# A change to a kernel

A Trainium2 kernel in raw Bass. Each change is traced through the code before it is run; then its result is given, and at the end why.

## The inputs

From the reference program:

~~~python
kernel_name = 'mk_xattn_ffn_d1_seqx_r2_7f987c'
~~~

The reference program's inputs, by name, type and shape:

~~~text
x: float32 [8, 512, 512]
ctx_1024: float32 [8, 77, 512]
_lenS2: int32 [8]
L0_xattn_Wq: float32 [512, 512]
L0_xattn_Wk: float32 [512, 512]
L0_xattn_Wv: float32 [512, 512]
L0_xattn_Wo: float32 [512, 512]
L0_ffn_gw1: float32 [128, 512]
L0_ffn_gb1: float32 [128]
L0_ffn_gw2: float32 [8, 128]
L0_ffn_gb2: float32 [8]
L0_ffn_qWm: float32 [512, 512]
L0_ffn_qU: float32 [8, 512, 16]
L0_ffn_qS: float32 [8, 16]
L0_ffn_qV: float32 [8, 16, 512]
L0_ffn_qb: float32 [512]
L0_ffn_kWm: float32 [512, 512]
L0_ffn_kU: float32 [8, 512, 16]
L0_ffn_kS: float32 [8, 16]
L0_ffn_kV: float32 [8, 16, 512]
L0_ffn_kb: float32 [512]
L0_ffn_vWm: float32 [512, 512]
L0_ffn_vU: float32 [8, 512, 16]
L0_ffn_vS: float32 [8, 16]
L0_ffn_vV: float32 [8, 16, 512]
L0_ffn_vb: float32 [512]
L0_ffn_oWm: float32 [512, 512]
L0_ffn_oU: float32 [8, 512, 16]
L0_ffn_oS: float32 [8, 16]
L0_ffn_oV: float32 [8, 16, 512]
L0_ffn_ob: float32 [512]
~~~

## The kernel

This version passes the check below. Parts that the changes do not touch are left out, as marked.

~~~python
from contextlib import ExitStack
import concourse.bass as bass
from concourse import mybir
ALU = mybir.AluOpType
ACT = mybir.ActivationFunctionType
AX = mybir.AxisListType
F32 = mybir.dt.float32
F32R = mybir.dt.float32r
I32 = mybir.dt.int32
U32 = mybir.dt.uint32
P = 128
B, S, D = 8, 512, 512
H, DH = 16, 32
NK = 77
NKP = NK + 1
E, R = 8, 16
DC = D // P
TT = S // P
HJ = H // DC
SCALE = float(DH) ** -0.5
MASKED = -1e20 * float(DH) ** 0.5
EPS = 1e-5
MASK_ROW, SHIFT_ROW = 3 * DH, 3 * DH + 1
# ... lines 24 to 73 stand in the diff
    if name == "load":
        n |= {"x_loaded": 16, "v1_loaded": 16}
    if name == "context":
        n |= {"v1_kept": 16 * B}
# ... lines 78 to 109 stand in the diff
        for key, k in increments(step).items():
            n[key] = n.get(key, 0) + k
    return n
class Count:
    def __init__(self, base, each=None, b=0):
        self.base, self.each, self.b, self.here = base, each or {}, b, {}
    def at(self, name, k=0):
        k += self.here.get(name, 0) + self.base.get(name, 0)
        return self.b * self.each[name] + k if self.each.get(name) else k
    def some(self, name, k=0):
        return self.at(name, k) >= 1 if not self.each else True
# ... lines 121 to 142 left out
def cross_and_mixture_attention(nc, x, ctxT, lens, Wq1, Wk1, Wv1, Wo1, gw1T, gb1, gw2T, gb2,
                                WmT, U, V, SV, qkb, vb, ob, ident, keypos, expert, rowcoef, out, v1_kept_hbm):
    ctx = ExitStack()
    with ctx:
        def sb(name, shape, dt=F32):
            return ctx.enter_context(nc.sbuf_tensor(name, shape, dt))
# ... lines 149 to 163 left out
        ones = sb("ones", [P, P])
# ... lines 165 to 168 left out
        x1 = sb("x1", [P, TT, D])
        kept = sb("kept", [P, TT, D])
        xhat = sb("xhat", [P, TT, D])
        XT = sb("XT", [P, DC, S])
# ... lines 173 to 175 left out
        Wvo = sb("Wvo", [P, DC, D])
        keys1 = sb("keys1", [P, DC, HJ, NKP], F32R)
        k1_hi = sb("k1_hi", [P, DC, NK], F32R)
# ... lines 179 to 185 stand in the diff
        probs = sb("probs", [P, 2 * HJ, S])
        inv_sum = sb("inv_sum", [P, S])
        negmax = sb("negmax", [P, P])
        shift = sb("shift", [HJ * TT, 2, P], F32R)
        bn = sb("bn", [P, TT, 6])
# ... lines 191 to 196 stand in the diff
        logits = sb("logits", [P, E])
        top = sb("top", [P, 8])
# ... lines 199 to 216 left out
        acc = bank("acc", 1)
        den = bank("den", 1)
        names = sorted({k for s in (PROLOGUE, BODY, EPILOGUE) for k in totals(s)})
        sems = {name: sem(name) for name in names}
# ... lines 221 to 223 left out
        consts_made = sem("consts_made")
        mask_step = sem("mask_step")
        def walk(engine, loop, handlers):
            pro, each = totals(PROLOGUE), totals(BODY)
            def segment(steps, count, before):
                banks = Banks(before)
                for step in steps:
                    if step[0] in handlers:
                        handlers[step[0]](count, step, banks)
                    elif bank_uses(step):
                        banks.last = (banks.last + bank_uses(step))[-2:]
                        banks.n += len(bank_uses(step))
                    count.advance(step)
            def row(n):
                return n
            c = Count({})
            c.row, c.ahead = None, row(0)
            segment(PROLOGUE, c, "")
            with loop(0, B - 1) as b:
                c = Count(pro, each, b)
                c.row, c.ahead = b, b + 1
                segment(BODY, c, "**")
            c = Count({k: pro.get(k, 0) + (B - 1) * each.get(k, 0) for k in {**pro, **each}})
            c.row, c.ahead = B - 1, None
            segment(EPILOGUE, c, "**")
# ... lines 249 to 252 left out
        def _(sp):
# ... lines 254 to 264 left out
                    sp.wait_ge(sems["pv_done"], c.at("pv_done"))
                sp.dma_start(x1[:], x[rows(c.ahead, 1)].rearrange("a (t p) d -> p (a t) d", p=P))\
                  .then_inc(sems["x_loaded"], 16)
                if c.row is not None:
                    sp.dma_start(V1[0:NK, :], v1_kept_hbm[rows(c.ahead, 1)].rearrange("a k d -> k (a d)"))\
                      .then_inc(sems["v1_loaded"], 16)
            def context(c, step, banks):
# ... lines 272 to 286 left out
                    sp.wait_ge(sems["dve_evacuated"], c.at("dve_evacuated", 2 * DC + b + 1))
                    sp.dma_start(v1_kept_hbm[b], xhat[0:NK, b % TT, :]).then_inc(sems["v1_kept"], 16)
                sp.wait_ge(sems["v1_kept"], 16 * B)
                sp.dma_start(V1[0:NK, :], v1_kept_hbm[0]).then_inc(sems["v1_loaded"], 16)
            def weff(c, step, banks):
                nxt = (step[1] + 1) % 4
                if step[1] == OP and c.ahead is None:
                    return
                for dc in range(DC):
# ... lines 296 to 301 stand in the diff
                    row = SHIFT_ROW + part
                    sp.dma_start(qs[row:row + 1, step[2] % 2, :, :].rearrange("p j (t n) -> p (j t) n", n=P)
                                 .bitcast(F32), shift[:, part, :].bitcast(F32))\
                      .then_inc(sems["shift_moved"], 16)
            def out2(c, step, banks):
                t = step[1]
# ... lines 308 to 314 stand in the diff
        def _(pool):
            for n, (what, value) in enumerate((
                    (ones[:], 1.0), (minus_half[:], -0.5), (negmax[:], 0.0),
                    (qs[MASK_ROW:MASK_ROW + 1, :, :, :].bitcast(F32), 1.0),
                    (ks[MASK_ROW:ROWS, :, :, :].bitcast(F32), 1.0),
                    (ks[MASK_ROW:MASK_ROW + 1, :, :, :].bitcast(F32), 0.0))):
# ... lines 321 to 327 stand in the diff
                    .then_inc(sems["rstd_ready"], 1)
            def residual(c, step, banks):
                pool.wait_ge(sems["dve_evacuated"], c.at("dve_evacuated"))
                if c.row is None:
                    pool.wait_ge(weights_loaded, 16 * 13)
                else:
                    pool.wait_ge(sems["out_stored"], c.at("out_stored"))
# ... lines 335 to 341 stand in the diff
            def xpose(c, step, banks):
                for t in range(TT):
                    p, _ = banks.next("A", c.at, {"A": 0, "D": 0})
                    act.wait_ge(sems["bank_full"], c.at("bank_full", t + 1))
                    nc.scalar.activation(XT[:, :, t * P:(t + 1) * P],
                                         pj[:, p, :].rearrange("p (c n) -> p c n", c=DC),
                                         ACT.Copy).then_inc(sems["act_evacuated"], 1)
            def exponentials(c, half, job, kt, done):
                keys = P if half == MIX else NK
                side = (kt if half == MIX else job) % 2
                read = kt - 1
                if c.some("pv_done", read):
                    act.wait_ge(sems["pv_done"], c.at("pv_done", read))
                for j in range(HJ):
# ... lines 356 to 366 stand in the diff
                for j in range(HJ):
                    src = pj[j * DH:(j + 1) * DH, p, :]
                    dst = stack[0:DH, slot, j, :]
                    if half == MIX:
                        ins = nc.scalar.activation(dst, src, ACT.Identity,
                                                   bias=qkb_sb[j * DH:(j + 1) * DH, w, job:job + 1])
# ... lines 373 to 387 stand in the diff
                    act.wait_ge(weights_loaded, 16 * 13)
                act.wait_ge(sems["bank_full"], c.at("bank_full", 1))
                nc.scalar.activation(hidden[:], pj[:, p, 0:1], ACT.Relu, bias=gb1_sb[:], scale=1.0 / S)\
                    .then_inc(sems["act_evacuated"], 1)
# ... lines 392 to 405 stand in the diff
            for b in range(B):
                nc.vector.tensor_scalar(valid[:, b, :], keypos_sb[:], lens_f[:, b:b + 1], None, ALU.is_lt)\
                    .then_inc(mask_step, 1)
            dve.wait_ge(mask_step, B + 1)
# ... lines 410 to 413 left out
            def context(c, step, banks):
# ... lines 415 to 419 left out
                        dve.wait_ge(sems["bank_full"], n)
# ... lines 421 to 424 left out
                            .then_inc(sems["dve_evacuated"], 1)
# ... lines 426 to 428 left out
                    dve.wait_ge(sems["bank_full"], n)
# ... lines 430 to 432 left out
                        .then_inc(sems["dve_evacuated"], 1)
            def keys1_stack(c, step, banks):
# ... lines 435 to 440 left out
                    dve.wait_ge(sems["dve_evacuated"], c.at("dve_evacuated"))
                else:
                    dve.wait_ge(sems["pv_done"], c.at("pv_done", -1))
# ... lines 444 to 456 left out
                for j in range(HJ):
                    then(nc.vector.tensor_copy(keys1[DH:2 * DH, :, j, 0:NK],
                                               k1_lo[j * DH:(j + 1) * DH].bitcast(F32)))
                for half in range(3):
                    a, b = ((0, 2), (2, 3), (3, 4))[half]
# ... lines 462 to 478 stand in the diff
                dve.wait_ge(sems["bank_full"], c.at("bank_full"))
                if c.row is None and step[0] == "ln1":
                    dve.wait_ge(sems["v1_kept"], 16 * B)
# ... lines 482 to 509 stand in the diff
                for j in range(HJ):
                    dve.wait_ge(sems["hi_done"], c.at("hi_done", j + 1))
# ... lines 512 to 516 left out
                        .then_inc(sems["dve_evacuated" if j == HJ - 1 else "lo_step"], 1)
            def shift_parts(c, step, banks):
                p, _ = banks.next("D", c.at, {"A": 0, "D": 0})
                dve.wait_ge(sems["bank_full"], c.at("bank_full", 1))
                if c.some("shift_moved"):
                    dve.wait_ge(sems["shift_moved"], c.at("shift_moved"))
                nc.vector.tensor_copy(shift[:, 0, :], pj[0:HJ * TT, p, 0:P]).then_inc(sems["shift_hi"], 1)
# ... lines 524 to 542 stand in the diff
                    .then_inc(sems["vs_ready"], 1)
            def weff(c, step, banks):
# ... lines 545 to 548 left out
                for dc in range(DC):
                    b, _ = banks.next("D", c.at, {"A": 0, "D": 0})
                    dve.wait_ge(sems[f"wm_loaded{dc}"], c.at(f"wm_loaded{dc}", 16))
                    dve.wait_ge(sems["bank_full"], c.at("bank_full", dc + 1))
                    nc.vector.tensor_tensor(dst[:, dc, :], pj[:, b, :], wm_ring[:, dc, :], ALU.add)\
                        .then_inc(sems["dve_evacuated"], 1)
# ... lines 555 to 561 stand in the diff
            def out1(c, step, banks):
                for t in range(TT):
                    p, _ = banks.next("D", c.at, {"A": 0, "D": 0})
# ... lines 565 to 570 stand in the diff
                dve.wait_ge(sems["residual_kept"], c.at("residual_kept"))
                dve.wait_ge(sems["bank_full"], c.at("bank_full", 1))
# ... lines 573 to 580 stand in the diff
                nc.vector.tensor_scalar(hiddenB[:], ones[:], hidden[:, 0:1], None, ALU.mult)\
                    .then_inc(sems["gate_step"], 1)
            def gate_top(c, step, banks):
                p, _ = banks.next("D", c.at, {"A": 0, "D": 0})
# ... lines 585 to 588 left out
                    ins.then_inc(sems["gate_step"], 1)
                    wait = settle if n == 1 else dve.wait_ge
                    wait(sems["gate_step"], c.at("gate_step", n))
                dve.wait_ge(sems["bank_full"], c.at("bank_full", 1))
                nc.vector.tensor_tensor(logits[:], pj[:, p, 0:E], gb2_sb[:], ALU.add)\
                    .then_inc(sems["dve_evacuated"], 1)
                settle(sems["dve_evacuated"], c.at("dve_evacuated", 1))
# ... lines 596 to 604 left out
                step_done(nc.vector.tensor_tensor(g[:, 7:9], sel[:], g[:, 5:7], ALU.mult))
                step_done(nc.vector.tensor_tensor(g[:, 9:10], g[:, 7:8], g[:, 8:9], ALU.add))
# ... lines 607 to 614 stand in the diff
            pe.wait_ge(consts_loaded, 64)
            pe.wait_ge(consts_made, 6)
# ... lines 617 to 621 left out
            def context(c, step, banks):
# ... lines 623 to 631 left out
                        mm.then_inc(sems["bank_full"], 1)
                for b in range(B):
                    p = take(c, banks, "D", used)
                    for dc in range(DC):
                        mm = nc.tensor.matmul(pj[0:NK, p, :], ctxT_sb[:, dc, b * NK:(b + 1) * NK],
                                              Wv1_sb[:, dc, :], start=(dc == 0), stop=(dc == DC - 1))
                    mm.then_inc(sems["bank_full"], 1)
            def xpose(c, step, banks):
                used = {"A": 0, "D": 0}
                for t in range(TT):
                    p = take(c, banks, "A", used)
                    pe.wait_ge(sems["xhat_ready"], c.at("xhat_ready", t + 1 - TT))
                    for dc in range(DC):
# ... lines 645 to 665 stand in the diff
                    else:
                        for j in range(HJ):
                            mm = nc.tensor.matmul(sc[:, n % 2, j * NKP:(j + 1) * NKP],
                                                  qs[0:MASK_ROW + 1, slot, j, n * P:(n + 1) * P],
                                                  keys1[0:MASK_ROW + 1, job, j, :], start=True, stop=True)
                        mm.then_inc(sems["scores_full"], 1)
            def scores_transposed(c, half, job, kt, j, done):
                slot = job % 2
                if kt == 0 and j == 0:
                    pe.wait_ge(sems["shift_moved"], c.at("shift_moved"))
                if c.some("exp_done", done - 1):
                    pe.wait_ge(sems["exp_done"], c.at("exp_done", done - 1))
                keys = P if half == MIX else NK
                lhsT = (ks[0:ROWS, slot, j, kt * P:(kt + 1) * P] if half == MIX
# ... lines 680 to 748 stand in the diff
                pe.wait_ge(sems["vs_ready"], c.at("vs_ready"))
                for dc in range(DC):
                    b = take(c, banks, "D", used)
                    nc.tensor.matmul(pj[:, b, :], vs[:, p % 2, dc * P:(dc + 1) * P], U_sb[:, p, :],
                                     start=True, stop=True).then_inc(sems["bank_full"], 1)
            def vproj(c, step, banks):
                used = {"A": 0, "D": 0}
                pe.wait_ge(sems["act_evacuated"], c.at("act_evacuated"))
                pe.wait_ge(sems["dve_evacuated"], c.at("dve_evacuated"))
                for t in range(TT):
                    p = take(c, banks, "D", used)
                    for dc in range(DC):
# ... lines 761 to 767 stand in the diff
                for dc in range(DC):
                    mm = nc.tensor.matmul(pj[:, p, :], srcT[:, dc, t * P:(t + 1) * P], W[:, dc, :],
                                          start=(dc == 0), stop=(dc == DC - 1))
                mm.then_inc(sems["bank_full"], 1)
            def out1(c, step, banks):
                used = {"A": 0, "D": 0}
                pe.wait_ge(sems["normed"], c.at("normed"))
# ... lines 775 to 782 stand in the diff
                pe.wait_ge(sems["gate_step"], c.at("gate_step"))
                for dc in range(DC):
                    mm = nc.tensor.matmul(pj[:, p, 0:1], gw1T_sb[:, dc, :], pooled[:, dc:dc + 1],
                                          start=(dc == 0), stop=(dc == DC - 1))
                mm.then_inc(sems["bank_full"], 1)
            def gate_top(c, step, banks):
                p = take(c, banks, "D", {"A": 0, "D": 0})
# ... lines 790 to 797 stand in the diff
    import numpy as np
    import concourse.bacc as bacc
    from concourse.bass_utils import run_bass_kernel_spmd
    w = {k.removeprefix("L0_ffn_"): np.asarray(v) for k, v in ffn.items()}
    at = np.arange(P)
# ... lines 803 to 833 left out
~~~

## The check

Each version is built for the chip and then run in the instruction-level simulator with its race detector on. The run must end, and the outputs must be finite and agree with the reference within bounds. A version can fail by a data race, a semaphore race, a deadlock, NaN or inf, wrong values, a read of memory that it has not written, or a refusal by the build. The simulator fills memory that was never written with NaN and refuses most reads of bytes that still belong to an earlier tile.

## Change 1, to the kernel above

~~~diff
--- before.py
+++ after.py
@@ -24,50 +24,44 @@
 ROWS = SHIFT_ROW + 2
 QP, KP, VP, OP = range(4)
 CROSS, MIX = 0, 1
+def mix_cycle(job, then, project):
+    return ([("attend", MIX, job, then), ("shift", *then), project[0], ("finish", MIX, job)] + project[1:])
+def cross_cycles():
+    steps = []
+    for job in range(DC):
+        steps.append(("attend", CROSS, job, None))
+        if job + 2 < DC:
+            steps.append(("proj", CROSS, job + 2, 0, None))
+        if job + 1 < DC:
+            steps += [("scores", CROSS, job + 1), ("shift", CROSS, job + 1), ("finish", CROSS, job)]
+    return steps
+MIX_START = [("weff", QP), ("weff", KP), ("proj", MIX, 0, 0, None), ("proj", MIX, 0, 1, None), ("load",),
+             ("weff", VP), ("vproj", (MIX, 0)), ("shift", MIX, 0), ("proj", MIX, 1, 0, None), ("ln1",),
+             ("proj", MIX, 1, 1, (MIX, 0)),
+             *mix_cycle(0, (MIX, 1), [("proj", MIX, 2, 0, None), ("proj", MIX, 2, 1, (MIX, 1))]),
+             *mix_cycle(1, (MIX, 2), [("proj", MIX, 3, 0, None), ("proj", MIX, 3, 1, (MIX, 2))])]
+SECOND_HALF = [("out1",), ("ln2",), ("out2", 1), ("xpose",), ("pooled",), ("out2", 2),
+               ("gate_hidden",), ("gate_top",), ("out2", 3), ("residual",)]
+PROLOGUE = ([("load",), ("context",), ("ln1",), ("keys1",), ("xpose",), ("proj", CROSS, 0, 0, None),
+             ("proj", CROSS, 1, 0, None), ("scores", CROSS, 0), ("shift", CROSS, 0)] + cross_cycles()
+            + [("finish", CROSS, 3)] + [step for step in SECOND_HALF if step[0] != "out2"])
+BODY = (MIX_START
+        + mix_cycle(2, (MIX, 3), [("xpose",), ("proj", CROSS, 0, 0, (MIX, 3)), ("keys1",)])
+        + mix_cycle(3, (CROSS, 0), [("proj", CROSS, 1, 0, None)])
+        + cross_cycles() + [("finish", CROSS, 3), ("weff", OP), ("out2", 0)] + SECOND_HALF)
+EPILOGUE = ([step for step in MIX_START if step[0] not in ("load", "ln1")]
+            + mix_cycle(2, (MIX, 3), [("weff", OP), ("first", MIX, 3)])
+            + [("attend", MIX, 3, None), ("finish", MIX, 3)] + [("out2", t) for t in range(TT)])
+BANK_USES = {"context": "D" * (2 * DC + B), "xpose": "A" * TT, "weff": "D" * DC, "vproj": "D" * TT,
+             "shift": "D", "out1": "D" * TT, "out2": "D", "gate_hidden": "A", "gate_top": "D", "proj": "D"}
 def score_tiles(half):
     return TT if half == CROSS else TT * HJ
-def scores_fill(half, job):
-    return ("scores", half, job, 0, score_tiles(half)) if half is not None else None
-def between(half, job, after):
-    steps = [("shift", half, job), ("norm",)]
-    if after is not None and after[0] == MIX:
-        steps += [("proj", *after, 0, None), ("proj", *after, 1, ("scoresT", half, job) if half == MIX else None)]
-    elif after is not None:
-        steps += [("proj", *after, 0, None)]
-    return steps
-def attend(half, job, then):
-    early = half == MIX and 1 <= job <= 2
-    return [("attend", half, job, early, scores_fill(*then))]
-CROSS_START = [("proj", CROSS, 0, 0, None), ("proj", CROSS, 1, 0, None),
-               ("only", scores_fill(CROSS, 0)), ("shift", CROSS, 0)]
-CROSS_REST = [
-    *attend(CROSS, 0, (CROSS, 1)), *between(CROSS, 1, (CROSS, 2)),
-    *attend(CROSS, 1, (CROSS, 2)), *between(CROSS, 2, (CROSS, 3)),
-    *attend(CROSS, 2, (CROSS, 3)), ("shift", CROSS, 3), ("norm",)]
-MIX_START = [("weff", QP), ("weff", KP), ("proj", MIX, 0, 0, None), ("proj", MIX, 0, 1, None), ("weff", VP),
-             ("vproj", ("scores", MIX, 0, 0, 12)), ("proj", MIX, 1, 0, ("scores", MIX, 0, 12, 16)),
-             ("shift", MIX, 0), ("proj", MIX, 1, 1, None),
-             *attend(MIX, 0, (MIX, 1)), *between(MIX, 1, (MIX, 2))]
-PROLOGUE = ([("load",), ("context",), ("ln1",), ("keys1",), ("xpose",)] + CROSS_START + CROSS_REST
-            + attend(CROSS, 3, (None, None))
-            + [("norm",), ("out1",), ("ln2",), ("xpose",), ("pooled",), ("gate_hidden",), ("gate_top",),
-               ("residual",)])
-BODY = (MIX_START + [("load",)]
-        + attend(MIX, 1, (MIX, 2)) + between(MIX, 2, (MIX, 3)) + [("ln1",), ("keys1",)]
-        + attend(MIX, 2, (MIX, 3)) + [("shift", MIX, 3), ("norm",), ("xpose",), ("proj", CROSS, 0, 0, None)]
-        + attend(MIX, 3, (CROSS, 0)) + [("shift", CROSS, 0), ("norm",), ("proj", CROSS, 1, 0, None)]
-        + CROSS_REST + [("weff", OP)] + attend(CROSS, 3, (None, None))
-        + [("norm",), ("out2", 0), ("out1",), ("ln2",), ("out2", 1), ("xpose",), ("pooled",), ("out2", 2),
-           ("gate_hidden",), ("gate_top",), ("out2", 3), ("residual",)])
-EPILOGUE = (MIX_START + attend(MIX, 1, (MIX, 2)) + between(MIX, 2, (MIX, 3)) + attend(MIX, 2, (MIX, 3))
-            + [("shift", MIX, 3), ("norm",), ("weff", OP)] + attend(MIX, 3, (None, None)) + [("norm",)]
-            + [("out2", t) for t in range(TT)])
-BANK_USES = {"context": "D" * (2 * DC + B), "xpose": "A" * TT, "weff": "D" * DC, "vproj": "D" * TT,
-             "shift": "D", "out1": "D" * TT, "out2": "D", "gate_hidden": "A", "gate_top": "D"}
+def scores_within(step):
+    return {"scores": step[1:], "vproj": step[-1], "attend": step[-1]}.get(step[0])
+def early_within(step):
+    return step[4] if step[0] == "proj" else step[1:] if step[0] == "first" else None
 def bank_uses(step):
-    return "D" if step[0] == "proj" else BANK_USES.get(step[0], "")
-def fill_of(step):
-    return step[-1] if isinstance(step[-1], tuple) else None
+    return BANK_USES.get(step[0], "")
 def increments(step):
     name, uses = step[0], bank_uses(step)
     n = {"bank_full": len(uses), "act_evacuated": uses.count("A"), "dve_evacuated": uses.count("D")}
@@ -78,32 +72,41 @@
     if name == "keys1":
         n |= {"keys1_step": 6 + 2 * HJ}
     if name in ("ln1", "ln2"):
-        n |= {"ln_step": 2 * TT + 1, "rstd_ready": 1, "xhat_ready": TT}
+        n |= {"ln_step": TT + 1 + TT * (name == "ln1"), "rstd_ready": 1, "xhat_ready": TT}
+    if name == "out1":
+        n |= {"ln_step": TT}
     if name == "proj":
-        n |= {"hi_done": HJ, "dup_done": 1, "lo_step": HJ - 1}
-    if name == "norm":
-        n |= {"sum_inverted": 1, "normed": 1}
-    fill = fill_of(step)
-    if fill and fill[0] == "scores":
-        n |= {"scores_full": fill[4] - fill[3], "rowmax_done": fill[4] - fill[3]}
-    if fill and fill[0] == "scoresT":
+        slot = step[2] % 2
+        n |= {"hi_done": HJ, "lo_step": HJ - 1}
+        n |= {f"q_dup{slot}": 16} if step[3] == 0 else {f"k_dup{slot}_01": 16, f"k_dup{slot}_23": 16}
+    if scores_within(step):
+        tiles = score_tiles(scores_within(step)[0])
+        n |= {"scores_full": tiles, "rowmax_done": tiles}
+    if early_within(step):
         n |= {"scoresT_full": HJ, "exp_done": HJ}
     if name == "shift":
         n |= {"shift_hi": 1, "shift_moved": 32}
     if name == "attend":
-        keys = S // P if step[1] == MIX else 1
-        n |= {"scoresT_full": HJ * (keys - step[3]), "exp_done": HJ * (keys - step[3]), "pv_done": keys}
+        keys, done = (TT - 1, TT - 1) if step[1] == MIX else (1, 0)
+        n |= {"scoresT_full": HJ * keys, "exp_done": HJ * keys, "pv_done": done}
+    if name == "finish":
+        n |= {"pv_done": 1, "copied": 2, "sum_inverted": 1, "normed": 1}
     if name == "weff":
         n |= {f"wm_loaded{dc}": 16 for dc in range(DC)} | {"vs_ready": int(step[1] != OP)}
     if name == "gate_top":
         n |= {"vs_ready": 1, "gate_step": 11, "gate_exp": 1}
-    if name in ("gate_hidden", "pooled"):
+    if name == "gate_hidden":
         n |= {"gate_step": 1}
+    if name == "pooled":
+        n |= {"gate_step": TT + 1}
     if name == "residual":
         n |= {"residual_kept": TT}
     if name == "out2":
         n |= {"out_stored": 16}
     return n
+def scores_by(place):
+    places = TT * DC - 1
+    return min(TT * HJ, -(-TT * HJ * place // places))
 def totals(steps):
     n = {}
     for step in steps:
@@ -179,7 +182,7 @@
         k1_lo = sb("k1_lo", [P, DC, NK], F32R)
         V1 = sb("V1", [P, D])
         V2 = sb("V2", [P, TT, D])
-        ctx1T = sb("ctx1T", [P, DC, S])
+        ctx1T = xhat
         ctx2T = sb("ctx2T", [P, DC, S])
         qs = sb("qs", [P, 2, HJ, S], F32R)
         ks = sb("ks", [P, 2, HJ, S], F32R)
@@ -191,6 +194,7 @@
         meanvar = sb("meanvar", [P, TT, 2])
         vareps = sb("vareps", [P, TT])
         rstd = sb("rstd", [P, TT])
+        tile_sums = sb("tile_sums", [P, DC, TT])
         pooled = sb("pooled", [P, DC])
         hidden = sb("hidden", [P, 1])
         hiddenB = sb("hiddenB", [P, P])
@@ -296,6 +300,19 @@
                     sp.wait_ge(sems["dve_evacuated"], c.at("dve_evacuated", dc + 1))
                     sp.dma_start(wm_ring[:, dc, :], WmT[nxt, dc * P:(dc + 1) * P, :])\
                       .then_inc(sems[f"wm_loaded{dc}"], 16)
+            def duplicate(c, step, banks):
+                _, half, job, w, _ = step
+                slot = job % 2
+                if w == 0:
+                    sp.wait_ge(sems["hi_done"], c.at("hi_done", HJ))
+                    sp.dma_start(qs[DH:2 * DH, slot, :, :].bitcast(F32), qs[0:DH, slot, :, :].bitcast(F32))\
+                      .then_inc(sems[f"q_dup{slot}"], 16)
+                    return
+                for j in (0, 2):
+                    sp.wait_ge(sems["hi_done"], c.at("hi_done", j + 2))
+                    sp.dma_start(ks[2 * DH:3 * DH, slot, j:j + 2, :].bitcast(F32),
+                                 ks[0:DH, slot, j:j + 2, :].bitcast(F32))\
+                      .then_inc(sems[f"k_dup{slot}_{j}{j + 1}"], 16)
             def move_shift(c, step, banks):
                 sp.wait_ge(sems["dve_evacuated"], c.at("dve_evacuated", 1))
                 for part in range(2):
@@ -308,7 +325,7 @@
                 sp.wait_ge(sems["dve_evacuated"], c.at("dve_evacuated", 1))
                 sp.dma_start(out[rows(c.row, 1), t * P:(t + 1) * P, :].rearrange("a p d -> p (a d)"),
                              kept[:, t, :]).then_inc(sems["out_stored"], 16)
-            walk(sp, sp.Fori, {"load": load, "context": context, "weff": weff, "shift": move_shift,
+            walk(sp, sp.Fori, {"load": load, "context": context, "weff": weff, "proj": duplicate, "shift": move_shift,
                                "out2": out2})
             sp.wait_ge(sems["out_stored"], 16 * B * TT)
         @block.gpsimd
@@ -321,7 +338,7 @@
                 nc.gpsimd.memset(what, value).then_inc(consts_made, 1)
                 pool.wait_ge(consts_made, n + 1)
             def inverse_deviation(c, step, banks):
-                pool.wait_ge(sems["ln_step"], c.at("ln_step", 2 * TT + 1))
+                pool.wait_ge(sems["ln_step"], c.at("ln_step", TT + 1 + TT * (step[0] == "ln1")))
                 if c.row is not None or step[0] == "ln2":
                     pool.wait_ge(sems["xhat_ready"], c.at("xhat_ready"))
                 nc.gpsimd.tensor_tensor(rstd[:], vareps[:], minus_half[:], ALU.pow)\
@@ -335,7 +352,13 @@
                 for t in range(TT):
                     nc.gpsimd.tensor_tensor(kept[:, t, :], x1[:, t, :], ob_sb[:], ALU.add)\
                         .then_inc(sems["residual_kept"], 1)
-            walk(pool, pool.Fori, {"ln1": inverse_deviation, "ln2": inverse_deviation,
+            def divide(c, step, banks):
+                _, half, job = step
+                out_ = (ctx1T, ctx2T)[half][:, job, :]
+                pool.wait_ge(sems["copied"], c.at("copied", 2))
+                pool.wait_ge(sems["sum_inverted"], c.at("sum_inverted", 1))
+                nc.gpsimd.tensor_tensor(out_, out_, inv_sum[:], ALU.mult).then_inc(sems["normed"], 1)
+            walk(pool, pool.Fori, {"finish": divide, "ln1": inverse_deviation, "ln2": inverse_deviation,
                                    "residual": residual})
         @block.scalar
         def _(act):
@@ -356,11 +379,13 @@
                     act.wait_ge(sems["scoresT_full"], c.at("scoresT_full", done + j + 1))
                     nc.scalar.activation(probs[0:keys, side * HJ + j, :], scT[0:keys, j % 2, :],
                                          ACT.Exp, scale=SCALE).then_inc(sems["exp_done"], 1)
+            def first(c, step, banks):
+                exponentials(c, *early_within(step), 0, 0)
             def proj(c, step, banks):
-                _, half, job, w, fill = step
+                _, half, job, w, early = step
                 slot = job % 2
-                if fill and fill[0] == "scoresT":
-                    exponentials(c, fill[1], fill[2], 0, 0)
+                if early:
+                    first(c, step, banks)
                 stack = (qs, ks)[w]
                 p, _ = banks.next("D", c.at, {"A": 0, "D": 0})
                 act.wait_ge(sems["bank_full"], c.at("bank_full", 1))
@@ -373,15 +398,18 @@
                     else:
                         ins = nc.scalar.activation(dst, src, ACT.Copy)
                     ins.then_inc(sems["hi_done"], 1)
-                act.wait_ge(sems["hi_done"], c.at("hi_done", HJ))
-                at = (DH, 2 * DH)[w]
-                nc.scalar.activation(stack[at:at + DH, slot, :, :],
-                                     stack[0:DH, slot, :, :].bitcast(F32), ACT.Copy)\
-                    .then_inc(sems["dup_done"], 1)
             def attend(c, step, banks):
-                _, half, job, early, _ = step
-                for kt in range(int(early), TT if half == MIX else 1):
-                    exponentials(c, half, job, kt, HJ * (kt - early))
+                _, half, job, _ = step
+                for kt in range(1, TT) if half == MIX else (0,):
+                    exponentials(c, half, job, kt, HJ * (kt - 1) if half == MIX else 0)
+            def finish(c, step, banks):
+                _, half, job = step
+                act.wait_ge(sems["pv_done"], c.at("pv_done", 1))
+                if c.some("normed"):
+                    act.wait_ge(sems["normed"], c.at("normed"))
+                nc.scalar.activation(inv_sum[:], den[:, 0, :], ACT.Copy).then_inc(sems["copied"], 1)
+                nc.scalar.activation((ctx1T, ctx2T)[half][:, job, :], acc[:, 0, :], ACT.Copy)\
+                    .then_inc(sems["copied"], 1)
             def gate_hidden(c, step, banks):
                 p, _ = banks.next("A", c.at, {"A": 0, "D": 0})
                 if c.row is None:
@@ -392,14 +420,14 @@
             def gate_top(c, step, banks):
                 act.wait_ge(sems["gate_step"], c.at("gate_step", 4))
                 nc.scalar.activation(g[:, 1:2], g[:, 0:1], ACT.Exp).then_inc(sems["gate_exp"], 1)
-            walk(act, act.Fori, {"xpose": xpose, "proj": proj, "attend": attend,
+            walk(act, act.Fori, {"xpose": xpose, "proj": proj, "first": first, "attend": attend,
+                                 "finish": finish,
                                  "gate_hidden": gate_hidden, "gate_top": gate_top})
         @block.vector
         def _(dve):
             def settle(semaphore, value):
                 dve.wait_ge(semaphore, value)
                 nc.vector.memset(carrier[:], 0.0)
-            last_attended = None
             dve.wait_ge(consts_loaded, 64)
             nc.vector.tensor_copy(lens_f[:], lens_i[:]).then_inc(mask_step, 1)
             dve.wait_ge(mask_step, 1)
@@ -462,17 +490,15 @@
                     then(nc.vector.tensor_copy(keys1[2 * DH:3 * DH, a:b, :, 0:NK],
                                                keys1[0:DH, a:b, :, 0:NK].bitcast(F32)))
             def layernorm(c, step, banks):
-                for t in range(TT):
-                    if step[0] == "ln1":
-                        if t == 0:
-                            dve.wait_ge(sems["x_loaded"], c.at("x_loaded"))
-                    else:
-                        dve.wait_ge(sems["dve_evacuated"], c.at("dve_evacuated", t + 1 - TT))
+                new = TT if step[0] == "ln1" else 0
+                if new:
+                    dve.wait_ge(sems["x_loaded"], c.at("x_loaded"))
+                for t in range(new):
                     nc.vector.bn_stats(bn[:, t, :], x1[:, t, :]).then_inc(sems["ln_step"], 1)
-                settle(sems["ln_step"], c.at("ln_step", TT))
+                settle(sems["ln_step"], c.at("ln_step", new))
                 for t in range(TT):
                     nc.vector.bn_aggr(meanvar[:, t, :], bn[:, t, :]).then_inc(sems["ln_step"], 1)
-                dve.wait_ge(sems["ln_step"], c.at("ln_step", 2 * TT))
+                dve.wait_ge(sems["ln_step"], c.at("ln_step", new + TT))
                 nc.vector.tensor_scalar(vareps[:], meanvar[:, :, 1], EPS, None, ALU.add)\
                     .then_inc(sems["ln_step"], 1)
                 dve.wait_ge(sems["rstd_ready"], c.at("rstd_ready", 1))
@@ -482,28 +508,24 @@
                 for t in range(TT):
                     nc.vector.tensor_scalar(xhat[:, t, :], x1[:, t, :], meanvar[:, t, 0:1], rstd[:, t:t + 1],
                                             ALU.subtract, ALU.mult).then_inc(sems["xhat_ready"], 1)
-            def reduce_scores(c, fill, first, end):
-                _, half, job, n0, _ = fill
-                for n in range(n0 + first, n0 + end):
-                    dve.wait_ge(sems["scores_full"], c.at("scores_full", n - n0 + 1))
-                    if half == MIX:
+            def reduce_scores(c, step, first, end):
+                for n in range(first, end):
+                    dve.wait_ge(sems["scores_full"], c.at("scores_full", n + 1))
+                    if scores_within(step)[0] == MIX:
                         out_, in_ = negmax[:, n:n + 1], sc[:, n % 2, :]
                     else:
                         out_ = negmax[:, n:HJ * TT:TT]
                         in_ = sc[:, n % 2, 0:HJ * NKP].rearrange("p (j k) -> p j k", j=HJ)
                     nc.vector.tensor_reduce(out_, in_, AX.X, ALU.max, negate=True)\
                         .then_inc(sems["rowmax_done"], 1)
-            def reduce_all(c, step):
-                fill = fill_of(step)
-                if fill and fill[0] == "scores":
-                    reduce_scores(c, fill, 0, fill[4] - fill[3])
-            def only(c, step, banks):
-                dve.wait_ge(consts_made, 6)
-                reduce_all(c, step)
+            def row_maxima(c, step, banks):
+                if scores_within(step):
+                    if c.row is None:
+                        dve.wait_ge(consts_made, 6)
+                    reduce_scores(c, step, 0, score_tiles(scores_within(step)[0]))
             def proj(c, step, banks):
-                _, half, job, w, fill = step
+                _, half, job, w, _ = step
                 slot = job % 2
-                reduce_all(c, step)
                 stack = (qs, ks)[w]
                 p, _ = banks.next("D", c.at, {"A": 0, "D": 0})
                 at = (2 * DH, DH)[w]
@@ -524,19 +546,9 @@
                 dve.wait_ge(sems["shift_hi"], c.at("shift_hi", 1))
                 nc.vector.tensor_tensor(shift[:, 1, :], pj[0:HJ * TT, p, 0:P], shift[:, 0, :].bitcast(F32),
                                         ALU.subtract).then_inc(sems["dve_evacuated"], 1)
-            def attend(c, step, banks):
-                nonlocal last_attended
-                last_attended = step[1], step[2]
-                reduce_all(c, step)
-            def norm(c, step, banks):
-                half, job = last_attended
-                dve.wait_ge(sems["pv_done"], c.at("pv_done"))
-                if c.some("normed"):
-                    dve.wait_ge(sems["normed"], c.at("normed"))
-                nc.vector.reciprocal(inv_sum[:], den[:, 0, :]).then_inc(sems["sum_inverted"], 1)
-                dve.wait_ge(sems["sum_inverted"], c.at("sum_inverted", 1))
-                nc.vector.tensor_tensor((ctx1T, ctx2T)[half][:, job, :], acc[:, 0, :], inv_sum[:], ALU.mult)\
-                    .then_inc(sems["normed"], 1)
+            def invert(c, step, banks):
+                dve.wait_ge(sems["copied"], c.at("copied", 1))
+                nc.vector.reciprocal(inv_sum[:], inv_sum[:]).then_inc(sems["sum_inverted"], 1)
             def scale_v(c, p, k):
                 dve.wait_ge(sems["bank_full"], c.at("bank_full", k))
                 nc.vector.tensor_scalar(vs[:, p % 2, :], V_sb[:, p, :], g[:, 10 + p:11 + p], None, ALU.mult)\
@@ -555,7 +567,7 @@
             def vproj(c, step, banks):
                 for t in range(TT):
                     p, _ = banks.next("D", c.at, {"A": 0, "D": 0})
-                    reduce_scores(c, step[1], 3 * t, 3 * t + 3)
+                    reduce_scores(c, step, scores_by(TT * t), scores_by(TT * t + DC - 1))
                     dve.wait_ge(sems["bank_full"], c.at("bank_full", t + 1))
                     nc.vector.tensor_tensor(V2[:, t, :], pj[:, p, :], vb_sb[:], ALU.add)\
                         .then_inc(sems["dve_evacuated"], 1)
@@ -565,6 +577,8 @@
                     dve.wait_ge(sems["bank_full"], c.at("bank_full", t + 1))
                     nc.vector.tensor_tensor(x1[:, t, :], pj[:, p, :], x1[:, t, :], ALU.add)\
                         .then_inc(sems["dve_evacuated"], 1)
+                    dve.wait_ge(sems["dve_evacuated"], c.at("dve_evacuated", t + 1))
+                    nc.vector.bn_stats(bn[:, t, :], x1[:, t, :]).then_inc(sems["ln_step"], 1)
             def out2(c, step, banks):
                 t = step[1]
                 p, _ = banks.next("D", c.at, {"A": 0, "D": 0})
@@ -573,8 +587,12 @@
                 nc.vector.tensor_tensor(kept[:, t, :], pj[:, p, :], kept[:, t, :], ALU.add)\
                     .then_inc(sems["dve_evacuated"], 1)
             def pool_tokens(c, step, banks):
-                dve.wait_ge(sems["act_evacuated"], c.at("act_evacuated"))
-                nc.vector.tensor_reduce(pooled[:], XT[:], AX.X, ALU.add).then_inc(sems["gate_step"], 1)
+                for t in range(TT):
+                    dve.wait_ge(sems["act_evacuated"], c.at("act_evacuated", t + 1 - TT))
+                    nc.vector.tensor_reduce(tile_sums[:, :, t:t + 1], XT[:, :, t * P:(t + 1) * P], AX.X,
+                                            ALU.add).then_inc(sems["gate_step"], 1)
+                dve.wait_ge(sems["gate_step"], c.at("gate_step", TT))
+                nc.vector.tensor_reduce(pooled[:], tile_sums[:], AX.X, ALU.add).then_inc(sems["gate_step"], 1)
             def gate_hidden(c, step, banks):
                 banks.next("A", c.at, {"A": 0, "D": 0})
                 dve.wait_ge(sems["act_evacuated"], c.at("act_evacuated", 1))
@@ -607,8 +625,9 @@
                 step_done(nc.vector.tensor_scalar(g[:, 10:14], SV_sb[:], g[:, 9:10], None, ALU.mult))
                 scale_v(c, QP, 0)
             walk(dve, dve.Fori, {"context": context, "keys1": keys1_stack, "ln1": layernorm,
-                                 "ln2": layernorm, "proj": proj, "only": only, "shift": shift_parts,
-                                 "attend": attend, "norm": norm, "pooled": pool_tokens, "weff": weff, "vproj": vproj, "out1": out1,
+                                 "ln2": layernorm, "proj": proj, "scores": row_maxima,
+                                 "shift": shift_parts, "attend": row_maxima, "finish": invert,
+                                 "pooled": pool_tokens, "weff": weff, "vproj": vproj, "out1": out1,
                                  "out2": out2, "gate_hidden": gate_hidden, "gate_top": gate_top})
         @block.tensor
         def _(pe):
@@ -645,21 +664,30 @@
                         mm = nc.tensor.transpose(pj[:, p, dc * P:(dc + 1) * P], xhat[:, t, dc * P:(dc + 1) * P],
                                                  ident_sb[:])
                     mm.then_inc(sems["bank_full"], 1)
-            def stacks_ready(c, half):
-                pe.wait_ge(sems["dve_evacuated"], c.at("dve_evacuated"))
-                pe.wait_ge(sems["dup_done"], c.at("dup_done"))
+            stacked = {}
+            def stacks_ready(c, half, job):
+                slot = job % 2
+                pe.wait_ge(sems["dve_evacuated"],
+                           c.at("dve_evacuated", stacked[half, job] - c.here.get("dve_evacuated", 0)))
+                pe.wait_ge(sems[f"q_dup{slot}"], c.at(f"q_dup{slot}"))
                 if half == CROSS:
                     pe.wait_ge(sems["keys1_step"], c.at("keys1_step"))
-            def scores(c, fill, first, end):
-                _, half, job, n0, n1 = fill
+                    if c.row is None:
+                        pe.wait_ge(mask_step, B + 3)
+                else:
+                    pe.wait_ge(sems[f"k_dup{slot}_01"], c.at(f"k_dup{slot}_01"))
+            def scores(c, step, first, end):
+                half, job = scores_within(step)
                 slot = job % 2
-                if first == 0:
-                    stacks_ready(c, half)
-                for n in range(n0 + first, min(n0 + end, n1)):
-                    if c.some("rowmax_done", n - n0 - 1):
-                        pe.wait_ge(sems["rowmax_done"], c.at("rowmax_done", n - n0 - 1))
+                for n in range(first, end):
+                    if n == 0:
+                        stacks_ready(c, half, job)
+                    if c.some("rowmax_done", n - 1):
+                        pe.wait_ge(sems["rowmax_done"], c.at("rowmax_done", n - 1))
                     if half == MIX:
                         j, t = n // TT, n % TT
+                        if n == 2 * TT:
+                            pe.wait_ge(sems[f"k_dup{slot}_23"], c.at(f"k_dup{slot}_23"))
                         nc.tensor.matmul(sc[:, n % 2, :], qs[0:3 * DH, slot, j, t * P:(t + 1) * P],
                                          ks[0:3 * DH, slot, j, :], start=True, stop=True)\
                             .then_inc(sems["scores_full"], 1)
@@ -680,69 +708,89 @@
                         else keys1[0:ROWS, job, j, 0:NK])
                 nc.tensor.matmul(scT[0:keys, j % 2, :], lhsT, qs[0:ROWS, slot, j, :],
                                  start=True, stop=True).then_inc(sems["scoresT_full"], 1)
-            def only(c, step, banks):
-                pe.wait_ge(mask_step, B + 3)
-                scores(c, step[1], 0, score_tiles(step[1][1]))
+            def scores_alone(c, step, banks):
+                scores(c, step, 0, score_tiles(step[1]))
+            def first(c, step, banks):
+                for j in range(HJ):
+                    scores_transposed(c, *early_within(step), 0, j, j)
             def proj(c, step, banks):
-                _, half, job, w, fill = step
+                _, half, job, w, early = step
                 if c.row is None:
                     pe.wait_ge(weights_loaded, 16 * 13)
                 pe.wait_ge(sems["act_evacuated"], c.at("act_evacuated"))
                 if half == MIX and job == 0:
                     pe.wait_ge(sems["dve_evacuated"], c.at("dve_evacuated", 0 if w == 0 else -1))
+                stacked[half, job] = c.here.get("dve_evacuated", 0) + 1
                 p = take(c, banks, "D", {"A": 0, "D": 0})
                 W = Wq1_sb if half == CROSS else Wqk[:, w]
                 for dc in range(DC):
                     mm = nc.tensor.matmul(pj[:, p, :], W[:, dc, job * P:(job + 1) * P], XT[:, dc, :],
                                           start=(dc == 0), stop=(dc == DC - 1))
-                    if dc == DC - 1:
-                        mm.then_inc(sems["bank_full"], 1)
-                    if fill and fill[0] == "scores":
-                        scores(c, fill, dc, dc + 1)
-                    if fill and fill[0] == "scoresT":
-                        scores_transposed(c, fill[1], fill[2], 0, dc, dc)
+                    if early and dc in (1, 2):
+                        scores_transposed(c, *early, 0, dc - 1, dc - 1)
+                mm.then_inc(sems["bank_full"], 1)
+                if early:
+                    for j in (2, 3):
+                        scores_transposed(c, *early, 0, j, j)
             def turn_shift(c, step, banks):
                 p = take(c, banks, "D", {"A": 0, "D": 0})
                 pe.wait_ge(sems["rowmax_done"], c.at("rowmax_done"))
                 nc.tensor.transpose(pj[:, p, 0:P], negmax[:], ident_sb[:]).then_inc(sems["bank_full"], 1)
-            def p_times_v(c, half, job, kt, exps):
+            def p_times_v(half, job, kt, to):
                 keys, key_tiles = (P, TT) if half == MIX else (NK, 1)
                 side = (kt if half == MIX else job) % 2
-                pe.wait_ge(sems["exp_done"], c.at("exp_done", exps))
-                if kt == 0:
-                    if c.some("normed"):
-                        pe.wait_ge(sems["normed"], c.at("normed"))
-                    if half == CROSS:
-                        pe.wait_ge(sems["v1_loaded"], c.at("v1_loaded"))
+                for j in range(HJ):
+                    head = (job * HJ + j) * DH
+                    lhsT = (ones[0:keys, 0:DH] if to is den else
+                            V2[:, kt, head:head + DH] if half == MIX else V1[0:NK, head:head + DH])
+                    mm = nc.tensor.matmul(to[j * DH:(j + 1) * DH, 0, :], lhsT,
+                                          probs[0:keys, side * HJ + j, :],
+                                          start=(kt == 0), stop=(kt == key_tiles - 1))
+                if to is den:
+                    mm.then_inc(sems["pv_done"], 1)
+            def attend(c, step, banks):
+                _, half, job, then = step
+                if half == CROSS:
+                    for j in range(HJ):
+                        scores_transposed(c, half, job, 0, j, j)
+                    return
+                tiles = score_tiles(then[0]) if then else 0
+                per_key_tile, skipped = 6, 5
+                places = per_key_tile * (TT - 1) - skipped
+                filled, place = 0, 0
+                def scores_between():
+                    nonlocal filled, place
+                    place += 1
+                    until = max(0, -(-tiles * (place - skipped) // places))
+                    if until > filled:
+                        scores(c, step, filled, until)
+                        filled = until
+                for kt in range(1, TT):
+                    done = HJ * (kt - 1)
+                    scores_transposed(c, half, job, kt, 0, done)
+                    scores_between()
+                    scores_transposed(c, half, job, kt, 1, done + 1)
+                    scores_between()
+                    pe.wait_ge(sems["exp_done"], c.at("exp_done", done))
+                    if kt == 1:
+                        pe.wait_ge(sems["copied"], c.at("copied"))
+                    p_times_v(half, job, kt - 1, acc)
+                    scores_between()
+                    scores_transposed(c, half, job, kt, 2, done + 2)
+                    scores_between()
+                    scores_transposed(c, half, job, kt, 3, done + 3)
+                    scores_between()
+                    p_times_v(half, job, kt - 1, den)
+                    scores_between()
+            def finish(c, step, banks):
+                _, half, job = step
+                pe.wait_ge(sems["exp_done"], c.at("exp_done"))
+                if half == CROSS:
+                    pe.wait_ge(sems["v1_loaded"], c.at("v1_loaded"))
+                    if c.some("copied"):
+                        pe.wait_ge(sems["copied"], c.at("copied"))
                 for to in (acc, den):
-                    for j in range(HJ):
-                        head = (job * HJ + j) * DH
-                        lhsT = (ones[0:keys, 0:DH] if to is den else
-                                V2[:, kt, head:head + DH] if half == MIX else V1[0:NK, head:head + DH])
-                        mm = nc.tensor.matmul(to[j * DH:(j + 1) * DH, 0, :], lhsT,
-                                              probs[0:keys, side * HJ + j, :],
-                                              start=(kt == 0), stop=(kt == key_tiles - 1))
-                mm.then_inc(sems["pv_done"], 1)
-            def attend(c, step, banks):
-                _, half, job, early, fill = step
-                key_tiles = TT if half == MIX else 1
-                tiles = score_tiles(fill[1]) if fill else 0
-                filled = 0
-                def take_fill(until):
-                    nonlocal filled
-                    if fill and until > filled:
-                        scores(c, fill, filled, until)
-                        filled = until
-                for kt in range(key_tiles + 1):
-                    for half_of_heads in range(2):
-                        if early <= kt < key_tiles:
-                            for j in (2 * half_of_heads, 2 * half_of_heads + 1):
-                                scores_transposed(c, half, job, kt, j, HJ * (kt - early) + j)
-                        if kt or not early:
-                            part = 2 * kt + half_of_heads + 1
-                            take_fill(min(tiles, -(-tiles * part // (2 * key_tiles))))
-                    if kt:
-                        p_times_v(c, half, job, kt - 1, HJ * (kt - early))
+                    p_times_v(half, job, TT - 1 if half == MIX else 0, to)
             def weff(c, step, banks):
                 p = step[1]
                 used = {"A": 0, "D": 0}
@@ -761,7 +809,7 @@
                         mm = nc.tensor.matmul(pj[:, p, :], XT[:, dc, t * P:(t + 1) * P], Wvo[:, dc, :],
                                               start=(dc == 0), stop=(dc == DC - 1))
                         if dc < DC - 1:
-                            scores(c, step[1], 3 * t + dc, 3 * t + dc + 1)
+                            scores(c, step, scores_by(TT * t + dc), scores_by(TT * t + dc + 1))
                     mm.then_inc(sems["bank_full"], 1)
             def project_out(c, banks, used, srcT, W, t):
                 p = take(c, banks, "D", used)
@@ -775,8 +823,9 @@
                 for t in range(TT):
                     project_out(c, banks, used, ctx1T, Wo1_sb, t)
             def out2(c, step, banks):
-                pe.wait_ge(sems["normed"], c.at("normed"))
-                pe.wait_ge(sems["dve_evacuated"], c.at("dve_evacuated"))
+                pe.wait_ge(sems["normed"], c.at("normed", -DC if c.ahead is not None else 0))
+                if step[1] == 0:
+                    pe.wait_ge(sems["dve_evacuated"], c.at("dve_evacuated"))
                 project_out(c, banks, {"A": 0, "D": 0}, ctx2T, Wvo, step[1])
             def gate_hidden(c, step, banks):
                 p = take(c, banks, "A", {"A": 0, "D": 0})
@@ -790,8 +839,8 @@
                 pe.wait_ge(sems["gate_step"], c.at("gate_step"))
                 nc.tensor.matmul(pj[:, p, 0:E], hiddenB[:], gw2T_sb[:], start=True, stop=True)\
                     .then_inc(sems["bank_full"], 1)
-            walk(pe, pe.Fori, {"context": context, "xpose": xpose, "proj": proj, "only": only,
-                               "shift": turn_shift, "attend": attend, "weff": weff, "vproj": vproj,
+            walk(pe, pe.Fori, {"context": context, "xpose": xpose, "proj": proj, "scores": scores_alone,
+                               "shift": turn_shift, "first": first, "attend": attend, "finish": finish, "weff": weff, "vproj": vproj,
                                "out1": out1, "out2": out2, "gate_hidden": gate_hidden,
                                "gate_top": gate_top})
 def kernel(x, ctx_1024, _lenS2, L0_xattn_Wq, L0_xattn_Wk, L0_xattn_Wv, L0_xattn_Wo, **ffn):
~~~

### Trace

1. Hunks in order.
 - Schedule: `mix_cycle`, `cross_cycles`, a new `finish` step, `load`/`ln1` moved into `MIX_START`, `vproj` now carrying `(MIX, 0)`.
 - `increments`: `ln_step`, `q_dup*`, `k_dup*`, `copied`, `pv_done`, `gate_step`; `scores_by` is added.
 - Buffers: `ctx1T = xhat`; `tile_sums` [128,4,4].
 - SP: `duplicate` copies the `qs`/`ks` high parts by DMA.
 - GpSimd: `divide` multiplies the context by `inv_sum`.
 - ScalarE: `first`; `finish` copies `den` and `acc` out.
 - VectorE: `bn_stats` moves into `out1`, `row_maxima`, `invert`, pooling by tile, `vproj` ranges from `scores_by`.
 - TensorE: `stacked`, split PV and score places in `attend`, `finish`, `vproj` ranges from `scores_by`, `out2` waits.

2. Does the alias `ctx1T = xhat` collide? ScalarE writes `xhat[:, job, :]` in CROSS `finish` after `pv_done` +1. TensorE raises that after its transposes of `xhat`, and the Trainium skill's tensor-engine page says matmuls complete in program order. `ln2` rewrites `xhat` only after `dve.wait_ge(sems["bank_full"], c.at("bank_full"))`, which counts `out1`'s four banks, so its readers are finished. In the prologue the DMA readers are held by the `v1_kept` wait. Closed.

3. Is normalisation ordered? ScalarE waits `pv_done` +1 and the old `normed`, writes `inv_sum` (`copied` +1), then the context (`copied` +2). VectorE waits `copied` +1 and inverts. GpSimd waits `copied` +2 and `sum_inverted` +1; both of its operands are in SBUF, legal for that engine. The next PV with `start` waits `copied`: in MIX under `if kt == 1`, in CROSS in `finish`. Closed.

4. Are `probs` slots reused too soon? MIX `first` writes side 0 after `pv_done` base-1, which covers kt 2 of the previous job for jobs 1 to 3, and `finish` of CROSS job 2 for job 0. For kt 1, 2, 3 the waits are base+0, +1, +2, exactly PV of kt-2. CROSS job 2 waits base-1, covering `finish` of job 0. The `scT` banks use `done - 1`, the count that frees bank j%2. Closed.

5. Do the duplicates arrive? `q_dup0`/`q_dup1` get 16 per q projection, and the k halves 16 each after `hi_done` +2 and +4. `stacks_ready` waits `q_dup` and `k_dup_01`; tile 8 waits `k_dup_23`. `stacked - c.here + c.here` makes the `dve_evacuated` target the one of that projection. Slot reuse comes after TensorE has waited for the earlier DMA. Closed for the ordinary score runs that pass through tile 8.

6. Layernorm and pooling counts. `out1` adds 4 to `ln_step` and `ln2` adds 5, and GpSimd waits for +5 at `ln2`. For `ln1` the sum is 9 on both sides. `pooled` adds 5 to `gate_step`, and its waits -3..0 on `act_evacuated` match the preceding `xpose`. Closed.

7. `attend` places: three key tiles give 18 places, 5 skipped, so 13 places. At place 6, `until` = ceil(16/13) = 2; at place 18 it is 16. `filled` carries the previous end, so no tile is lost. Closed. The x1 waits inside `load` are partly left out and nothing is guessed about them.

8. `vproj` has no such carried value. Its helper is
 `places = TT * DC - 1` = 15 and `min(TT * HJ, -(-TT * HJ * place // places))` = ceil(16·place/15), capped at 16.
 Values: place 0→0, 1→2, 2→3, 3→4, 4→5, 5→6, 6→7, 7→8, 8→9, 11→12, 12→13, 13→14, 14→15, 15→16.
 TensorE calls `scores(c, step, scores_by(TT * t + dc), scores_by(TT * t + dc + 1))`, but under the unchanged `if dc < DC - 1:`. Are the places contiguous across t?
 - t=0: dc 0, 1, 2 give [0,2), [2,3), [3,4): tiles 0..3.
 - Place 3 (dc=3), [4,5), is not called.
 - t=1: [5,6), [6,7), [7,8): tiles 5, 6, 7.
 - Place 7, [8,9), is not called.
 - t=2: tiles 9, 10, 11. Place 11, [12,13), is not called.
 - t=3: tiles 13, 14, 15.
 Thirteen tiles are issued, while `increments` declares `score_tiles(MIX)` = 16 for `scores_full` and `rowmax_done`. Tiles 4, 8 and 12 are missing.

9. Does VectorE compensate? It calls `reduce_scores(c, step, scores_by(TT * t), scores_by(TT * t + DC - 1))`: t=0 is [0,4), t=1 is [5,8), t=2 [9,12), t=3 [13,16). It skips the same tiles, yet its waits use the tile number, not the number issued.
 With base F for `scores_full` and R for `rowmax_done` at the first body row:
 - After t=0 TensorE has issued 4 tiles and VectorE has reduced 4: F+4, R+4. VectorE evacuates the t=0 bank.
 - TensorE at t=1, n=5: `pe.wait_ge(sems["rowmax_done"], c.at("rowmax_done", n - 1))` wants R+4, met. The matmul raises `scores_full` to F+5.
 - TensorE then takes n=6 and wants R+5.
 - VectorE at t=1, n=5: `dve.wait_ge(sems["scores_full"], c.at("scores_full", n + 1))` wants F+6, but the value is F+5.
 TensorE needs VectorE's fifth reduction, and VectorE needs TensorE's sixth tile. No other step in progress increments either semaphore: GpSimd never touches them, and ScalarE touches neither. Both are stuck for ever.

10. Could an earlier fault stop it first? The prologue has no `vproj`. Its score runs use full ranges through `scores_alone` over [0, 4), and steps 2 to 6 found its ordering closed. Aliasing `ctx1T` frees 8 KiB per partition while `tile_sums` adds 64 bytes, so space is not the issue. The skipped tile 8 would also drop the `k_dup_23` wait and leave stale maxima in `negmax`, but execution never gets that far.

11. Forecast: the prologue runs, and at the first body row TensorE waits on `rowmax_done` R+5 in `vproj` t=1 while VectorE waits on `scores_full` F+6. This is certain on every schedule, since it rests on counts alone. The run hangs before wrong maxima could reach an output.

Verdict before the run: it deadlocks (chance of passing: 2 in 100).

### Result

The version deadlocked.

~~~text
DeadlockException: Deadlock detected!
simulate(): machine quiescent with 16 timeline(s) still parked — deadlock:
  Core 0: DVE waits for PE, PE waits for DVE.
  The program has branches, so an instruction said to be still to come may never run.
  Core 0: DVE is stuck at I-1825 (TensorReduce, kernel.py:519): scores_full (Sem124) is 21 and must be >= 22. PE I-3450 (Matmult, kernel.py:691) adds 1 on each pass of its loop, and PE is stuck in that loop at I-3476; 137 more instructions would add to it.
  Core 0: PE is stuck at I-3476 (Matmult, kernel.py:691): rowmax_done (Sem121) is 20 and must be >= 21. DVE I-1805 (TensorReduce, kernel.py:51
~~~

## Trying a fix

Steps 8 and 9 found this. With prologue base 16, DVE's `scores_full` at 21 needing 22 is F+5 against F+6; PE's `rowmax_done` at 20 needing 21 is R+4 against R+5. The message is cut. A repair must cover tiles 4, 8 and 12 on both engines.

~~~diff
--- before.py
+++ after.py
@@ -568,5 +568,5 @@
                 for t in range(TT):
                     p, _ = banks.next("D", c.at, {"A": 0, "D": 0})
-                    reduce_scores(c, step, scores_by(TT * t), scores_by(TT * t + DC - 1))
+                    reduce_scores(c, step, scores_by(TT * t), scores_by(TT * t + DC))
                     dve.wait_ge(sems["bank_full"], c.at("bank_full", t + 1))
                     nc.vector.tensor_tensor(V2[:, t, :], pj[:, p, :], vb_sb[:], ALU.add)\
@@ -809,7 +809,7 @@
                         mm = nc.tensor.matmul(pj[:, p, :], XT[:, dc, t * P:(t + 1) * P], Wvo[:, dc, :],
                                               start=(dc == 0), stop=(dc == DC - 1))
-                        if dc < DC - 1:
-                            scores(c, step, scores_by(TT * t + dc), scores_by(TT * t + dc + 1))
-                    mm.then_inc(sems["bank_full"], 1)
+                        if dc == DC - 1:
+                            mm.then_inc(sems["bank_full"], 1)
+                        scores(c, step, scores_by(TT * t + dc), scores_by(TT * t + dc + 1))
             def project_out(c, banks, used, srcT, W, t):
                 p = take(c, banks, "D", used)
~~~

TensorE and VectorE now cover [0,5), [5,9), [9,13) and [13,16), so 16 tiles match the declared counts and tile 8 takes its `k_dup` wait. `bank_full` rises before each group's last score tile, and VectorE reduces that tile before evacuating, which closes no cycle: the bank of two turns earlier is already free by then. No space changes. The risk is a second fault in the attend or finish steps that the hang hid. Chance of passing: 82 in 100.

The patched version passed the check.

The run bears this out: TensorE now issues 16 tiles and VectorE reduces 16, in joined ranges; the patched version was not run on a chip. It cures the fault and restores the wait at tile 8. It gives up having all of a group's score tiles ahead of its `bank_full` increment, so each V2 evacuation in the first three groups also follows a tile issued after that increment. The fourth group is an exception to what the try says of every group: `scores_by(15)` and `scores_by(16)` are both 16, so no tile follows its increment. Spreading the tiles over the 12 guarded places would serve too, if `scores_by` used 12 places and both engines numbered them `3 * t + dc`, joined from group to group.

## Why change 1 failed

The rule comes from the code: `scores` and `reduce_scores` wait by tile number while each semaphore rises once per tile issued, so every tile must be issued once and in order. Before the change `3 * t + dc` on TensorE and `3 * t` to `3 * t + 3` on VectorE joined end to end, and `proj` took tiles 12 to 15. A chip would hang too (not run): the circular wait is in the program's own semaphores.

The trace in hindsight. The forecast was right. Step 8 decided it by tabulating `scores_by` and finding "Thirteen tiles are issued"; step 9 turned that into the circular wait. Both hold. The stop at the second group of the first `vproj` shows that TensorE and VectorE got through the prologue. It does not settle the closings of steps 2 to 7 for later steps of the body; the patched version, which keeps those lines, does so for the simulator only. Step 7 notes that waits in `load` are left out and rests nothing on them. Step 10's second fault, the lost `k_dup` wait and stale `negmax` columns, is absent from the patched version, where tile 8 is scored in group 1.

To carry over. When work is spread over loop places by a rounding formula and some places are guarded out, tabulate the ranges actually called on both engines and check that they join end to end and sum to the declared count, because waits indexed by item number can hang once an item is skipped.
